# Ordering of the FFN evacuation scratch buffer in a hand-synchronised macaron transformer kernel (FFN, attention, FFN)

A Trainium2 kernel in raw Bass for eight cores, reviewed for correctness before it was run.

## The reference

~~~python
import numpy as np
import jax
import jax.numpy as jnp
def _softmax(x, axis=-1):
    return jax.nn.softmax(x, axis=axis)
def _gelu(x):
    return jax.nn.gelu(x, approximate=True)
def _silu(x):
    return jax.nn.silu(x)
def _sigmoid(x):
    return jax.nn.sigmoid(x)
def _layernorm(x, axis=-1, eps=1e-5):
    m = jnp.mean(x, axis=axis, keepdims=True)
    v = jnp.var(x, axis=axis, keepdims=True)
    return (x - m) / jnp.sqrt(v + eps)
def _scatter_add(tgt, idx, src, axis=0):
    return tgt.at[idx].add(src)
def _segment_sum(src, seg, n):
    return jax.ops.segment_sum(src, seg, n)
kernel_name = 'mk_macaron_d1_jaxref_1024_02a5f0'
def setup_inputs(seed: int = 0):
    np.random.seed(seed)
    _w = jnp.asarray
    def _L0_attn_setup():
        import jax, jax.numpy as jnp
        import numpy as np
        D_MODEL = 1024
        N_HEADS = 16
        HEAD_DIM = D_MODEL // N_HEADS
        key = jax.random.key(seed)
        ks = jax.random.split(key, 9)
        B, T = (2, 2048)
        s = 1.0 / np.sqrt(D_MODEL)
        x = jax.random.normal(ks[0], (B, T, D_MODEL), dtype=jnp.float32)
        Wq = jax.random.uniform(ks[1], (D_MODEL, D_MODEL), jnp.float32, -s, s)
        bq = jax.random.uniform(ks[2], (D_MODEL,), jnp.float32, -s, s)
        Wk = jax.random.uniform(ks[3], (D_MODEL, D_MODEL), jnp.float32, -s, s)
        bk = jax.random.uniform(ks[4], (D_MODEL,), jnp.float32, -s, s)
        Wv = jax.random.uniform(ks[5], (D_MODEL, D_MODEL), jnp.float32, -s, s)
        bv = jax.random.uniform(ks[6], (D_MODEL,), jnp.float32, -s, s)
        Wp = jax.random.uniform(ks[7], (D_MODEL, D_MODEL), jnp.float32, -s, s)
        bp = jax.random.uniform(ks[8], (D_MODEL,), jnp.float32, -s, s)
        return {'x': x, 'Wq': Wq, 'bq': bq, 'Wk': Wk, 'bk': bk, 'Wv': Wv, 'bv': bv, 'Wp': Wp, 'bp': bp}
    _L0_attn_in = _L0_attn_setup()
    def _L0_ffn_setup():
        import jax, jax.numpy as jnp
        import numpy as np
        E = 8
        K = 2
        D = 1024
        B, N = (4, 4096)
        DC = 512
        key = jax.random.key(seed)
        ks = jax.random.split(key, 6)
        x = jax.random.normal(ks[0], (B, N, D), jnp.float32)
        cond = jax.random.normal(ks[1], (B, N, DC), jnp.float32)
        mask = jnp.ones((B, N), jnp.float32)
        W_shared = jax.random.normal(ks[2], (D, D), jnp.float32) * 0.02
        W_expert = jax.random.normal(ks[3], (D, D), jnp.float32) * 0.02
        W_gate = jax.random.normal(ks[4], (D, E - 1), jnp.float32) * 0.02
        bias = jnp.zeros((D,), jnp.float32)
        return dict(x=x, cond=cond, mask=mask, W_shared=W_shared, W_expert=W_expert, W_gate=W_gate, bias=bias)
    _L0_ffn_in = _L0_ffn_setup()
    _d = {
        "L0_attn_x": _L0_attn_in["x"],
        "L0_attn_Wq": _L0_attn_in["Wq"],
        "L0_attn_bq": _L0_attn_in["bq"],
        "L0_attn_Wk": _L0_attn_in["Wk"],
        "L0_attn_bk": _L0_attn_in["bk"],
        "L0_attn_Wv": _L0_attn_in["Wv"],
        "L0_attn_bv": _L0_attn_in["bv"],
        "L0_attn_Wp": _L0_attn_in["Wp"],
        "L0_attn_bp": _L0_attn_in["bp"],
        "L0_ffn_cond": _L0_ffn_in["cond"],
        "L0_ffn_mask": _L0_ffn_in["mask"],
        "L0_ffn_W_shared": _L0_ffn_in["W_shared"],
        "L0_ffn_W_expert": _L0_ffn_in["W_expert"],
        "L0_ffn_W_gate": _L0_ffn_in["W_gate"],
        "L0_ffn_bias": _L0_ffn_in["bias"],
    }
    _x0 = _d["L0_attn_x"]
    _d["L0_attn_x"] = jax.random.normal(jax.random.fold_in(jax.random.key(seed), 1), (16, 2048, 1024), dtype=_x0.dtype)
    del _x0
    return _d
def reference(L0_attn_x, L0_attn_Wq, L0_attn_bq, L0_attn_Wk, L0_attn_bk, L0_attn_Wv, L0_attn_bv, L0_attn_Wp, L0_attn_bp, L0_ffn_cond, L0_ffn_mask, L0_ffn_W_shared, L0_ffn_W_expert, L0_ffn_W_gate, L0_ffn_bias):
    def _L0_attn_ref(x, Wq, bq, Wk, bk, Wv, bv, Wp, bp):
        import jax, jax.numpy as jnp
        import numpy as np
        D_MODEL = 1024
        N_HEADS = 16
        HEAD_DIM = D_MODEL // N_HEADS
        B, T, C = x.shape
        H, Dh = (N_HEADS, HEAD_DIM)
        q = (x @ Wq.T + bq).reshape(B, T, H, Dh).transpose(0, 2, 1, 3)
        k = (x @ Wk.T + bk).reshape(B, T, H, Dh).transpose(0, 2, 1, 3)
        v = (x @ Wv.T + bv).reshape(B, T, H, Dh).transpose(0, 2, 1, 3)
        scale = 1.0 / np.sqrt(Dh).astype(np.float32)
        att = jnp.einsum('bhqd,bhkd->bhqk', q, k) * scale
        causal = jnp.tril(jnp.ones((T, T), dtype=bool))
        att = jnp.where(causal[None, None], att, -jnp.inf)
        att = jax.nn.softmax(att, axis=-1)
        y = jnp.einsum('bhqk,bhkd->bhqd', att, v)
        y = y.transpose(0, 2, 1, 3).reshape(B, T, C)
        return y @ Wp.T + bp
    def _L0_ffn_ref(x, cond, mask, W_shared, W_expert, W_gate, bias):
        import jax, jax.numpy as jnp
        import numpy as np
        E = 8
        K = 2
        D = 1024
        B, N = (4, 4096)
        DC = 512
        b, n, d = x.shape
        T = b * n
        xf = x.reshape(T, d)
        scores = jax.nn.softmax(xf @ W_gate, axis=-1)
        expert_weights, _ = jax.lax.top_k(scores, K)
        expert_weights = expert_weights / expert_weights.sum(-1, keepdims=True)
        expert_indices = (jnp.arange(T * K) % E).reshape(T, K)
        te = expert_indices.reshape(-1)
        w = expert_weights.reshape(-1)
        capacity = K * T // E
        order = jnp.argsort(te, stable=True)
        sorted_e = te[order]
        hist = jnp.bincount(te, length=E)
        starts = jnp.concatenate([jnp.zeros((1,), hist.dtype), jnp.cumsum(hist)[:-1]])
        pos = jnp.arange(T * K) - starts[sorted_e]
        valid = pos < capacity
        dest = jnp.where(valid, sorted_e * capacity + pos, E * capacity)
        tok = order // K
        gathered = jnp.zeros((E * capacity + 1, d), x.dtype).at[dest].set(xf[tok])
        gathered = gathered[:-1]
        y = gathered @ W_expert.T
        contrib = w[order][:, None] * y[jnp.minimum(dest, E * capacity - 1)]
        moe_out = jnp.zeros((T, d), x.dtype).at[tok].add(jnp.where(valid[:, None], contrib, 0.0))
        shared = xf @ W_shared.T
        out = (shared + moe_out + bias).reshape(b, n, d)
        return out
    x = L0_attn_x
    x = x + 0.5 * _L0_ffn_ref(_layernorm(x, axis=-1), L0_ffn_cond, L0_ffn_mask, L0_ffn_W_shared, L0_ffn_W_expert, L0_ffn_W_gate, L0_ffn_bias)
    x = x + _L0_attn_ref(_layernorm(x, axis=-1), L0_attn_Wq, L0_attn_bq, L0_attn_Wk, L0_attn_bk, L0_attn_Wv, L0_attn_bv, L0_attn_Wp, L0_attn_bp)
    x = x + 0.5 * _L0_ffn_ref(_layernorm(x, axis=-1), L0_ffn_cond, L0_ffn_mask, L0_ffn_W_shared, L0_ffn_W_expert, L0_ffn_W_gate, L0_ffn_bias)
    return x
~~~

## The kernel before

This version failed with a data race:

~~~text
RaceCondition: Single-core race (core 0)
WRITE(JUNK) without proper synchronization with prior op READ(JUNK) which is DVE instruction #71, but this WRITE is only synchronized with DVE instructions through #70.
Prior Instruction I-10704 : DVE TensorScalarPtr out=[dt.float32@XC_set:[[4096, 128], [1, 512]]] in=[dt.float32@PSA_set:[[4096, 128], [1, 512]], 1, dt.float32@JUNK_set:[[512, 128], [1, 512]]] op0=AluOpType.mult reverse0=False op1=AluOpType.add reverse1=False apply_transpose=False is_tensor_scalar_addr=False is_scalar_tensor_tensor=True is_tensor_tensor_scan=False negate_second_output=False  update:S[v_ev]++1
Current Instruction I-10707 : DVE TensorScalarPtr out=[dt.float32@JUNK_set:[[512, 128], [1, 512]]] in=[dt.float32@PSA_set+1536:[[4096, 128], [1, 512]], dt.float32@GGATE_set:[[4, 128], [1, 1]], dt.float32@XC_set+512:[[4096, 128], [1, 512]]] op0=AluOpType.mult reverse0=False op1=AluOpType.add reverse1=False apply_transpose=False is_tensor_scalar_addr=False is_scalar_tensor_tensor=True is_tensor_tensor_scan=False negate_second_output=False  update:S[v_chain]++1
~~~

~~~python
import contextlib
import numpy as np
import concourse.bass as bass
import concourse.mybir as mybir
from concourse.bass_utils import run_bass_kernel_spmd
F32 = mybir.dt.float32
BF16 = mybir.dt.bfloat16
AF = mybir.ActivationFunctionType
ALU = mybir.AluOpType
AX = mybir.AxisListType
D = 1024
NH = 16
DH = 64
SEQ = 2048
NSEQ = 2
NCH = 4
NCHG = NSEQ * NCH
CH = 512
NT = 4
DCN = 8
HPN = 8
EPS = 1e-5
RS8 = 2.0 ** -1.5
def jp_count(c):
    return 2 * (c + 1)
def jp_before(g, hp):
    full = sum(HPN * jp_count(x % NCH) for x in range(g))
    return full + hp * jp_count(g % NCH)
class Chain:
    def __init__(self, eng, sem):
        self.eng, self.sem, self.n = eng, sem, 0
    def step(self, instr):
        instr.then_inc(self.sem, 1)
        self.n += 1
    def wait(self):
        if self.n:
            self.eng.wait_ge(self.sem, self.n)
def build_program():
    nc = bass.Bass("TRN2", target_bir_lowering=False)
    x_in = nc.dram_tensor("x", [NSEQ * SEQ, D], F32, kind="ExternalInput").ap()
    out = nc.dram_tensor("out", [NSEQ * SEQ, D], F32, kind="ExternalOutput").ap()
    wts = nc.dram_tensor("wts", [D, D], F32, kind="ExternalInput").ap()
    wte = nc.dram_tensor("wte", [D, D], F32, kind="ExternalInput").ap()
    wtq = nc.dram_tensor("wtq", [D, D], F32, kind="ExternalInput").ap()
    wtk = nc.dram_tensor("wtk", [D, D], F32, kind="ExternalInput").ap()
    wtv = nc.dram_tensor("wtv", [D, D], F32, kind="ExternalInput").ap()
    wtp = nc.dram_tensor("wtp", [D, D], F32, kind="ExternalInput").ap()
    wg = nc.dram_tensor("wg", [D, 7], F32, kind="ExternalInput").ap()
    b_q = nc.dram_tensor("b_q", [1, D], F32, kind="ExternalInput").ap()
    b_k = nc.dram_tensor("b_k", [1, D], F32, kind="ExternalInput").ap()
    b_v = nc.dram_tensor("b_v", [1, D], F32, kind="ExternalInput").ap()
    b_p = nc.dram_tensor("b_p", [1, D], F32, kind="ExternalInput").ap()
    b_f = nc.dram_tensor("b_f", [1, D], F32, kind="ExternalInput").ap()
    wscr = nc.dram_tensor("wscr", [3, 2, 128, DCN, 512], BF16, kind="Internal").ap()
    with contextlib.ExitStack() as st:
        def sb(name, shape, dt):
            return st.enter_context(nc.sbuf_tensor(name, shape, dt))
        def sem(name):
            return st.enter_context(nc.semaphore(name))
        WS_T = sb("WS_T", [128, DCN, D], BF16)
        WE_T = sb("WE_T", [128, DCN, D], BF16)
        WP_T = sb("WP_T", [128, DCN, D], BF16)
        WSTR = sb("WSTR", [128, 2, DCN, 512], BF16)
        WG = sb("WG", [128, DCN, 7], BF16)
        BQR = sb("BQR", [1, D], BF16)
        BKR = sb("BKR", [1, D], BF16)
        BVR = sb("BVR", [1, D], BF16)
        BF2 = sb("BF2", [1, D], BF16)
        BPR = sb("BPR", [1, D], BF16)
        TRI = sb("TRI", [128, 128], BF16)
        IDE = sb("IDE", [128, 128], BF16)
        ONESR = sb("ONESR", [1, 512], BF16)
        ONESB = sb("ONESB", [65, 64], BF16)
        ONES16 = sb("ONES16", [16, 128], BF16)
        I16F = sb("I16F", [16, 16], F32)
        BD = sb("BD", [128, DCN, 16], BF16)
        g_c = sem("g_const")
        d_b = sem("d_bias")
        d_stg = sem("d_stage")
        d_scr = sem("d_wscr")
        v_cast = sem("v_cast")
        v_bias = sem("v_bias")
        g_vb = sem("g_vb_ones")
        d_x = [sem("d_x%d" % t) for t in range(NT)]
        d_o = [sem("d_o%d" % t) for t in range(NT)]
        d_w = [sem("d_w%d" % i) for i in range(2)]
        d_ot = sem("d_ot")
        p_tr = sem("p_tr")
        p_ff = sem("p_ff")
        p_q = sem("p_q")
        p_k = sem("p_k")
        p_v = sem("p_v")
        p_nm = sem("p_nm")
        p_mh = sem("p_mh")
        p_s = sem("p_s")
        p_pv = sem("p_pv")
        p_r = sem("p_r")
        p_dl = sem("p_dl")
        v_ch = sem("v_chain")
        v_st = sem("v_st")
        v_ap = sem("v_ap")
        v_xt = sem("v_xt")
        v_gl = sem("v_gl")
        v_ev = sem("v_ev")
        v_q = sem("v_q")
        v_k = sem("v_k")
        v_vv = sem("v_vv")
        v_sq = sem("v_sq")
        v_dm = sem("v_dm")
        v_mb = sem("v_mb")
        v_mk = sem("v_mk")
        v_rb = sem("v_rb")
        v_ot = sem("v_ot")
        v_dl = sem("v_dl")
        a_ch = sem("a_chain")
        a_ln = sem("a_ln")
        a_ge = sem("a_ge")
        a_mb = sem("a_mb")
        a_ex = sem("a_ex")
        a_rg = sem("a_rg")
        with nc.sbuf_tensor("STG", [128, DCN, D], F32) as STG, \
             nc.sbuf_tensor("STGB", [128, DCN, D], BF16) as STGB, \
             nc.sbuf_tensor("BSTG", [1, 6, D], F32) as BSTG, \
             nc.sbuf_tensor("WGS", [128, DCN, 7], F32) as WGS:
            pass
        KT = sb("KT", [128, HPN, SEQ], BF16)
        VB = sb("VB", [128, 16, NH, 65], BF16)
        QT = sb("QT", [128, HPN, CH], BF16)
        XC = sb("XC", [128, NT, D], F32)
        XN = sb("XN", [128, 3, D], BF16)
        XNT = sb("XNT", [128, DCN, CH], BF16)
        OT = sb("OT", [128, HPN, CH], BF16)
        OTMP = sb("OTMP", [64, 512], BF16)
        PT = sb("PT", [128, 8, 512], BF16)
        JUNK = sb("JUNK", [128, 512], F32)
        SQS = sb("SQS", [128, 2, 512], BF16)
        RBB = sb("RBB", [64, 512], F32)
        SGR = sb("SGR", [65, 512], F32)
        RGB = sb("RGB", [65, 2, 512], BF16)
        BNS = sb("BNS", [128, NT, 12], F32)
        STAT = sb("STAT", [128, 6, NT], F32)
        SMW = sb("SMW", [128, NT, 4], F32)
        GD = sb("GD", [128, NT, 8], F32)
        GEX = sb("GEX", [128, NT, 8], F32)
        GW = sb("GW", [128, 13], F32)
        GC = sb("GC", [128, 8], F32)
        GGATE = sb("GGATE", [128, NT], F32)
        NRM = sb("NRM", [16, 8], F32)
        D16 = sb("D16", [16, 16], BF16)
        MBC = sb("MBC", [128, 16], F32)
        MBCC = sb("MBCC", [128, 1], F32)
        PSA = st.enter_context(nc.psum_tensor("PSA", [128, 4096], F32))
        def bank(b, w=512, off=0):
            return PSA[:, b * 512 + off: b * 512 + off + w]
        def off_of(c, j):
            return (j - 4 * c) * 128 if j >= 4 * c else 0
        def ln_n(g, ln, t):
            return 12 * g + 4 * ln + t
        def ff_n(g, ln, u):
            return 16 * g + (8 if ln == 2 else 0) + u
        def gt_n(g, ln, t):
            return 8 * g + (4 if ln == 2 else 0) + t
        def mask_n(g, hp, jp):
            return 2 * (HPN * g + hp) + (jp - 2 * (g % NCH))
        SCR = [(wtq, RS8), (wtk, RS8), (wtv, 1.0)]
        def gpsimd_program(e):
            ch = Chain(e, g_c)
            ch.step(e.memset(TRI[:, :], 0.0))
            ch.wait()
            ch.step(e.affine_select(out=TRI[:, :], in_=TRI[:, :], compare_op=ALU.is_gt,
                                    fill=1.0, base=0, pattern=[[-1, 128]], channel_multiplier=1))
            ch.wait()
            ch.step(e.memset(ONESR[:, :], 1.0))
            ch.wait()
            ch.step(e.memset(ONESB[64:65, :], 1.0))
            ch.wait()
            ch.step(e.memset(ONES16[:, :], 1.0))
            ch.wait()
            ch.step(e.memset(IDE[:, :], 0.0))
            ch.wait()
            ch.step(e.affine_select(out=IDE[:, :], in_=IDE[:, :], compare_op=ALU.not_equal,
                                    fill=1.0, base=0, pattern=[[-1, 128]], channel_multiplier=1))
            ch.wait()
            ch.step(e.memset(I16F[:, :], 0.0))
            ch.wait()
            ch.step(e.affine_select(out=I16F[:, :], in_=I16F[:, :], compare_op=ALU.not_equal,
                                    fill=1.0, base=0, pattern=[[-1, 16]], channel_multiplier=1))
            ch.wait()
            ch.step(e.memset(BD[:, :, :], 0.0))
            for dc in range(DCN):
                ch.wait()
                ch.step(e.memset(BD[0:64, dc, 2 * dc:2 * dc + 1], 1.0))
                ch.wait()
                ch.step(e.memset(BD[64:128, dc, 2 * dc + 1:2 * dc + 2], 1.0))
            ch.wait()
            e.wait_ge(v_cast, 6)
            e.wait_ge(d_scr, 16 * 6)
            e.memset(VB[:, :, :, 64:65], 1.0).then_inc(g_vb, 1)
        G_CONST = 26
        def sync_program(e):
            for i, b in enumerate((b_q, b_k, b_v, b_f, b_p)):
                e.dma_start(out=BSTG[0:1, i, :], in_=b).then_inc(d_b, 16)
            e.dma_start(out=WGS[:, :, :], in_=wg.rearrange("(c p) g -> p c g", p=128)).then_inc(d_b, 16)
            for i, src in enumerate((wts, wte, wtp, wtq, wtk, wtv)):
                if i:
                    e.wait_ge(v_cast, i)
                e.dma_start(out=STG[:, :, :],
                            in_=src.rearrange("(c p) o -> p c o", p=128)).then_inc(d_stg, 16)
                if i >= 3:
                    e.wait_ge(v_cast, i + 1)
                    for half in range(2):
                        e.dma_start(out=wscr[i - 3, half],
                                    in_=STGB[:, :, half * 512:(half + 1) * 512]).then_inc(d_scr, 16)
            e.wait_ge(d_scr, 16 * 6)
            e.wait_ge(g_vb, 1)
            for t in range(NT):
                e.dma_start(out=XC[:, t, :], in_=x_in[t * 128:(t + 1) * 128, :]).then_inc(d_x[t], 16)
            for g in range(NCHG):
                for hp in range(HPN):
                    e.wait_ge(v_ot, 16 * g + 2 * hp + 2)
                    e.dma_start(out=OT[64:128, hp, :], in_=OTMP[:, :]).then_inc(d_ot, 16)
                for t in range(NT):
                    base = g * CH + t * 128
                    e.wait_ge(v_ev, ff_n(g, 2, 2 * t + 1) + 1)
                    e.dma_start(out=out[base:base + 128, :], in_=XC[:, t, :]).then_inc(d_o[t], 16)
                    if g + 1 < NCHG:
                        e.wait_ge(d_o[t], 16 * (g + 1))
                        e.dma_start(out=XC[:, t, :],
                                    in_=x_in[base + CH:base + CH + 128, :]).then_inc(d_x[t], 16)
            for t in range(NT):
                e.wait_ge(d_o[t], 16 * NCHG)
        def tensor_program(e):
            e.wait_ge(g_c, G_CONST)
            e.wait_ge(v_bias, 6)
            def transposes(g, ln, t):
                n = ln_n(g, ln, t)
                slot = n % 3
                tb = (6 + t % 2) * 512
                e.wait_ge(v_ap, n + 1)
                if n >= 2:
                    e.wait_ge(v_xt, n - 1)
                for dc in range(DCN):
                    pv = PSA[:, tb + dc * 64:tb + dc * 64 + 64].bitcast(BF16)
                    i = e.transpose(pv, XN[:, slot, dc * 128:(dc + 1) * 128], IDE[:, :])
                i.then_inc(p_tr, 1)
            def ffn(g, ln):
                if ln == 0:
                    if g == 0:
                        e.wait_ge(v_cast, 6)
                    transposes(g, ln, 0)
                else:
                    e.wait_ge(v_dl, 4 * g + 4)
                    transposes(g, ln, 0)
                for u in range(8):
                    t, oh = divmod(u, 2)
                    bs, be = 2 * (u % 2), 2 * (u % 2) + 1
                    gb = 4 + t % 2
                    tl = slice(t * 128, (t + 1) * 128)
                    ohs = slice(oh * 512, (oh + 1) * 512)
                    e.wait_ge(v_xt, ln_n(g, ln, t) + 1)
                    if ff_n(g, ln, u) >= 2:
                        e.wait_ge(v_ev, ff_n(g, ln, u) - 1)
                    if oh == 0 and t >= 2:
                        e.wait_ge(v_gl, gt_n(g, ln, t - 2) + 1)
                    for dc in range(DCN):
                        e.matmul(bank(bs), XNT[:, dc, tl], WS_T[:, dc, ohs], start=(dc == 0), stop=False)
                    e.matmul(bank(bs), ONESR[0:1, 0:128], BF2[0:1, ohs], start=False, stop=True)
                    for dc in range(DCN):
                        i = e.matmul(bank(be), XNT[:, dc, tl], WE_T[:, dc, ohs],
                                     start=(dc == 0), stop=(dc == DCN - 1))
                    if oh == 0:
                        for dc in range(DCN):
                            i = e.matmul(bank(gb, 7, (t // 2) * 8), XNT[:, dc, tl], WG[:, dc, :],
                                         start=(dc == 0), stop=(dc == DCN - 1))
                    i.then_inc(p_ff, 1)
                    if oh == 0 and t + 1 < NT:
                        transposes(g, ln, t + 1)
            def qkv(g):
                e.wait_ge(v_xt, ln_n(g, 1, NT - 1) + 1)
                e.wait_ge(v_ev, ff_n(g, 0, 7) + 1)
                for hp in range(HPN):
                    sl = hp // 4
                    col = slice((hp % 4) * 128, (hp % 4 + 1) * 128)
                    if hp % 4 == 0:
                        e.wait_ge(d_w[sl], 16 * (3 * g + 1))
                    if hp >= 2:
                        e.wait_ge(v_q, 8 * g + hp - 1)
                    for dc in range(DCN):
                        e.matmul(bank(hp % 2), WSTR[:, sl, dc, col], XNT[:, dc, :],
                                 start=(dc == 0), stop=False)
                    e.matmul(bank(hp % 2), BQR[0:1, hp * 128:(hp + 1) * 128], ONESR[0:1, 0:512],
                             start=False, stop=True).then_inc(p_q, 1)
                for hp in range(HPN):
                    sl = hp // 4
                    col = slice((hp % 4) * 128, (hp % 4 + 1) * 128)
                    if hp % 4 == 0:
                        e.wait_ge(d_w[sl], 16 * (3 * g + 2))
                    if hp >= 2:
                        e.wait_ge(v_k, 8 * g + hp - 1)
                    for dc in range(DCN):
                        e.matmul(bank(2 + hp % 2), WSTR[:, sl, dc, col], XNT[:, dc, :],
                                 start=(dc == 0), stop=False)
                    e.matmul(bank(2 + hp % 2), BKR[0:1, hp * 128:(hp + 1) * 128], ONESR[0:1, 0:512],
                             start=False, stop=True).then_inc(p_k, 1)
                for t in range(NT):
                    pb = 4 + 2 * (t % 2)
                    tl = slice(t * 128, (t + 1) * 128)
                    if t == 0:
                        e.wait_ge(d_w[0], 16 * (3 * g + 3))
                        e.wait_ge(d_w[1], 16 * (3 * g + 3))
                    if t >= 2:
                        e.wait_ge(v_vv, 4 * g + t - 1)
                    for half in range(2):
                        for dc in range(DCN):
                            e.matmul(bank(pb + half), XNT[:, dc, tl], WSTR[:, half, dc, :],
                                     start=(dc == 0), stop=False)
                        i = e.matmul(bank(pb + half), ONESR[0:1, 0:128],
                                     BVR[0:1, half * 512:(half + 1) * 512], start=False, stop=True)
                    i.then_inc(p_v, 1)
            def norms(g):
                e.wait_ge(v_k, 8 * g + 8)
                for i in range(2):
                    for hp in range(HPN):
                        n = 16 * g + 8 * i + hp
                        e.wait_ge(v_sq, n + 1)
                        e.matmul(PSA[0:16, i * 512:(i + 1) * 512], BD[:, hp, :], SQS[:, hp % 2, :],
                                 start=(hp == 0), stop=(hp == HPN - 1)).then_inc(p_nm, 1)
                e.wait_ge(v_dm, g + 1)
                e.matmul(PSA[:, 1024:1040], ONES16[:, :], D16[:, :],
                         start=True, stop=True).then_inc(p_mh, 1)
            def scores(g, hp, jp):
                c = g % NCH
                n = jp_before(g, hp) + jp
                if n:
                    e.wait_ge(a_ex, n)
                for h in (2 * hp, 2 * hp + 1):
                    hb = 64 * (h % 2)
                    for j in (2 * jp, 2 * jp + 1):
                        off = off_of(c, j)
                        b = 2 * (h % 2) + (j % 2)
                        i = e.matmul(bank(b, 512 - off, off), KT[hb:hb + 64, hp, j * 128:(j + 1) * 128],
                                     QT[hb:hb + 64, hp, off:512], start=True, stop=True)
                i.then_inc(p_s, 1)
            def values(g, hp, jp):
                c = g % NCH
                kend = 4 * (c + 1)
                e.wait_ge(a_ex, jp_before(g, hp) + jp + 1)
                if jp >= 2 * c:
                    e.wait_ge(v_mk, mask_n(g, hp, jp) + 1)
                if jp == 0 and g + hp:
                    e.wait_ge(v_ot, 16 * g + 2 * hp)
                for h in (2 * hp, 2 * hp + 1):
                    for j in (2 * jp, 2 * jp + 1):
                        off = off_of(c, j)
                        sl = 4 * (h % 2) + (j % 4)
                        i = e.matmul(PSA[0:65, (4 + h % 2) * 512 + off:(5 + h % 2) * 512],
                                     VB[:, j, h, :], PT[:, sl, off:512],
                                     start=(j == 0), stop=(j == kend - 1))
                i.then_inc(p_pv, 1)
            def recips(g, hp):
                for h in (2 * hp, 2 * hp + 1):
                    n = 16 * g + h
                    e.wait_ge(a_rg, n + 1)
                    if n >= 2:
                        e.wait_ge(v_rb, n - 1)
                    e.matmul(PSA[0:64, (6 + h % 2) * 512:(7 + h % 2) * 512], ONESB[64:65, :],
                             RGB[64:65, h % 2, :], start=True, stop=True).then_inc(p_r, 1)
            def attention(g):
                e.wait_ge(v_mb, g + 1)
                e.wait_ge(v_vv, 4 * g + 4)
                if g == 0:
                    e.wait_ge(g_vb, 1)
                JP = jp_count(g % NCH)
                for hp in range(HPN):
                    scores(g, hp, 0)
                    if hp:
                        recips(g, hp - 1)
                    for jp in range(1, JP):
                        scores(g, hp, jp)
                        values(g, hp, jp - 1)
                    values(g, hp, JP - 1)
                recips(g, HPN - 1)
            def delta(g):
                e.wait_ge(v_ot, 16 * g + 16)
                e.wait_ge(d_ot, 16 * (8 * g + 8))
                for t in range(NT):
                    pb = 2 * (t % 2)
                    tl = slice(t * 128, (t + 1) * 128)
                    if t >= 2:
                        e.wait_ge(v_dl, 4 * g + t - 1)
                    for half in range(2):
                        for hp in range(DCN):
                            e.matmul(bank(pb + half), OT[:, hp, tl],
                                     WP_T[:, hp, half * 512:(half + 1) * 512],
                                     start=(hp == 0), stop=False)
                        i = e.matmul(bank(pb + half), ONESR[0:1, 0:128],
                                     BPR[0:1, half * 512:(half + 1) * 512], start=False, stop=True)
                    i.then_inc(p_dl, 1)
            for g in range(NCHG):
                ffn(g, 0)
                for t in range(NT):
                    transposes(g, 1, t)
                qkv(g)
                norms(g)
                attention(g)
                delta(g)
                ffn(g, 2)
        def vector_program(e):
            ch = Chain(e, v_ch)
            def dep(instr):
                ch.step(instr)
            e.wait_ge(d_b, 16 * 6)
            e.tensor_scalar_mul(BQR[0:1, :], BSTG[0:1, 0, :], RS8).then_inc(v_bias, 1)
            e.tensor_scalar_mul(BKR[0:1, :], BSTG[0:1, 1, :], RS8).then_inc(v_bias, 1)
            e.tensor_copy(BVR[0:1, :], BSTG[0:1, 2, :]).then_inc(v_bias, 1)
            e.tensor_scalar_mul(BF2[:, :], BSTG[0:1, 3, :], 0.5).then_inc(v_bias, 1)
            e.tensor_copy(BPR[:, :], BSTG[0:1, 4, :]).then_inc(v_bias, 1)
            e.tensor_copy(WG[:, :, :], WGS[:, :, :]).then_inc(v_bias, 1)
            for i, (dst, scale) in enumerate(((WS_T, 0.5), (WE_T, 0.5), (WP_T, 1.0),
                                              (STGB, RS8), (STGB, RS8), (STGB, 1.0))):
                e.wait_ge(d_stg, 16 * (i + 1))
                if i > 3:
                    e.wait_ge(d_scr, 32 * (i - 3))
                e.tensor_scalar_mul(dst[:, :, :], STG[:, :, :], scale).then_inc(v_cast, 1)
            def stats(g, ln, t):
                if ln == 0:
                    e.wait_ge(d_x[t], 16 * (g + 1))
                elif ln == 1:
                    e.wait_ge(v_ev, ff_n(g, 0, 2 * t + 1) + 1)
                else:
                    e.wait_ge(v_dl, 4 * g + t + 1)
                e.bn_stats(BNS[:, t, 0:6], XC[:, t, 0:512])
                dep(e.bn_stats(BNS[:, t, 6:12], XC[:, t, 512:1024]))
                mvt = BNS[:, t, 1:12:3]
                vvt = BNS[:, t, 2:12:3]
                ch.wait()
                dep(e.tensor_mul(SMW[:, t, :], mvt, mvt))
                ch.wait()
                dep(e.scalar_tensor_tensor(SMW[:, t, :], SMW[:, t, :], 256.0, vvt, ALU.mult, ALU.add))
                ch.wait()
                dep(e.tensor_reduce(STAT[:, 5, t:t + 1], SMW[:, t, :], axis=AX.X, op=ALU.add))
                dep(e.tensor_reduce(STAT[:, 0, t:t + 1], mvt, axis=AX.X, op=ALU.add))
                ch.wait()
                dep(e.tensor_scalar_mul(STAT[:, 0, t:t + 1], STAT[:, 0, t:t + 1], 0.25))
                ch.wait()
                dep(e.tensor_mul(STAT[:, 1, t:t + 1], STAT[:, 0, t:t + 1], STAT[:, 0, t:t + 1]))
                ch.wait()
                dep(e.scalar_tensor_tensor(STAT[:, 2, t:t + 1], STAT[:, 5, t:t + 1], 1.0 / 1024.0,
                                           STAT[:, 1, t:t + 1], ALU.mult, ALU.subtract))
                ch.wait()
                e.tensor_scalar(STAT[:, 2, t:t + 1], STAT[:, 2, t:t + 1], EPS, None,
                                ALU.add).then_inc(v_st, 1)
            def apply_ln(g, ln, t):
                n = ln_n(g, ln, t)
                e.wait_ge(a_ln, n + 1)
                if n >= 3:
                    e.wait_ge(p_tr, n - 2)
                e.tensor_scalar(XN[:, n % 3, :], XC[:, t, :], STAT[:, 0, t:t + 1], STAT[:, 4, t:t + 1],
                                ALU.subtract, ALU.mult).then_inc(v_ap, 1)
            def copy_xnt(g, ln, t):
                n = ln_n(g, ln, t)
                tb = (6 + t % 2) * 512
                e.wait_ge(p_tr, n + 1)
                if t == 0:
                    if ln == 1:
                        e.wait_ge(p_ff, ff_n(g, 0, 7) + 1)
                    elif ln == 2:
                        e.wait_ge(p_v, 4 * g + 4)
                    elif g:
                        e.wait_ge(p_ff, ff_n(g - 1, 2, 7) + 1)
                e.tensor_copy(XNT[:, :, t * 128:(t + 1) * 128],
                              PSA[:, tb:tb + 512].bitcast(BF16).rearrange(
                                  "p (c f) -> p c f", c=DCN)).then_inc(v_xt, 1)
            def gate(g, ln, t):
                gv = bank(4 + t % 2, 7, (t // 2) * 8)
                n = gt_n(g, ln, t)
                e.wait_ge(p_ff, ff_n(g, ln, 2 * t) + 1)
                ch.wait()
                dep(e.tensor_reduce(GC[:, 0:1], gv, axis=AX.X, op=ALU.max))
                ch.wait()
                e.tensor_scalar(GD[:, t, 0:7], gv, GC[:, 0:1], None, ALU.subtract).then_inc(v_gl, 1)
                e.wait_ge(a_ge, n + 1)
                dep(e.tensor_reduce(GC[:, 1:2], GEX[:, t, 0:7], axis=AX.X, op=ALU.add))
                dep(e.tensor_single_scalar(GW[:, 0:7], GD[:, t, 0:7], 0.0, ALU.is_equal))
                ch.wait()
                dep(e.tensor_sub(GW[:, 0:7], GEX[:, t, 0:7], GW[:, 0:7]))
                ch.wait()
                dep(e.tensor_reduce(GC[:, 2:3], GW[:, 0:7], axis=AX.X, op=ALU.max))
                ch.wait()
                dep(e.tensor_scalar(GC[:, 3:4], GC[:, 2:3], 1.0, None, ALU.add))
                dep(e.reciprocal(GC[:, 5:6], GC[:, 1:2]))
                ch.wait()
                dep(e.tensor_mul(GC[:, 4:5], GC[:, 3:4], GC[:, 5:6]))
                ch.wait()
                dep(e.reciprocal(GC[:, 6:7], GC[:, 4:5]))
                ch.wait()
                dep(e.tensor_mul(GGATE[:, t:t + 1], GC[:, 4:5], GC[:, 6:7]))
                ch.wait()
            def evac(g, ln, u):
                t, oh = divmod(u, 2)
                bs, be = 2 * (u % 2), 2 * (u % 2) + 1
                ohs = slice(oh * 512, (oh + 1) * 512)
                e.wait_ge(p_ff, ff_n(g, ln, u) + 1)
                ch.wait()
                dep(e.scalar_tensor_tensor(JUNK[:, :], bank(be), GGATE[:, t:t + 1], XC[:, t, ohs],
                                           ALU.mult, ALU.add))
                ch.wait()
                i = e.scalar_tensor_tensor(XC[:, t, ohs], bank(bs), 1.0, JUNK[:, :], ALU.mult, ALU.add)
                i.then_inc(v_ev, 1)
            def ffn(g, ln):
                for t in range(3):
                    apply_ln(g, ln, t)
                copy_xnt(g, ln, 0)
                for u in range(8):
                    t, oh = divmod(u, 2)
                    if oh == 0 and t + 1 < NT:
                        copy_xnt(g, ln, t + 1)
                        if t == 0:
                            apply_ln(g, ln, 3)
                    if oh == 0:
                        gate(g, ln, t)
                    evac(g, ln, u)
                    if oh == 1:
                        if ln == 0:
                            stats(g, 1, t)
                        elif g + 1 < NCHG:
                            stats(g + 1, 0, t)
            def qkv(g):
                c = g % NCH
                for hp in range(HPN):
                    e.wait_ge(p_q, 8 * g + hp + 1)
                    e.tensor_copy(QT[:, hp, :], bank(hp % 2)).then_inc(v_q, 1)
                for hp in range(HPN):
                    e.wait_ge(p_k, 8 * g + hp + 1)
                    e.tensor_copy(KT[:, hp, c * 512:(c + 1) * 512], bank(2 + hp % 2)).then_inc(v_k, 1)
                if g == 0:
                    e.wait_ge(g_vb, 1)
                for t in range(NT):
                    pb = 4 + 2 * (t % 2)
                    e.wait_ge(p_v, 4 * g + t + 1)
                    e.tensor_copy(VB[:, c * 4 + t, :, 0:64],
                                  PSA[:, pb * 512:(pb + 2) * 512].rearrange(
                                      "p (h v) -> p h v", h=16)).then_inc(v_vv, 1)
            def norms(g):
                c = g % NCH
                e.wait_ge(v_q, 8 * g + 8)
                e.wait_ge(v_k, 8 * g + 8)
                for i in range(2):
                    for hp in range(HPN):
                        n = 16 * g + 8 * i + hp
                        src = QT[:, hp, :] if i == 0 else KT[:, hp, c * 512:(c + 1) * 512]
                        if n >= 2:
                            e.wait_ge(p_nm, n - 1)
                        e.tensor_mul(SQS[:, hp % 2, :], src, src).then_inc(v_sq, 1)
                e.wait_ge(p_nm, 16 * g + 16)
                dep(e.reduce_max(NRM[:, 0:1], PSA[0:16, 0:512], axis=AX.X))
                dep(e.reduce_max(NRM[:, 1:2], PSA[0:16, 512:1024], axis=AX.X))
                ch.wait()
                if c == 0:
                    dep(e.tensor_copy(NRM[:, 2:3], NRM[:, 1:2]))
                else:
                    dep(e.tensor_tensor(NRM[:, 2 + c % 2:3 + c % 2], NRM[:, 2 + (c + 1) % 2:3 + (c + 1) % 2],
                                        NRM[:, 1:2], ALU.max))
                ch.wait()
                dep(e.tensor_add(NRM[:, 4:5], NRM[:, 0:1], NRM[:, 2 + c % 2:3 + c % 2]))
                ch.wait()
                e.tensor_scalar(D16[:, :], I16F[:, :], NRM[:, 4:5], -0.55,
                                ALU.mult, ALU.mult).then_inc(v_dm, 1)
                e.wait_ge(a_mb, g + 1)
                e.tensor_reduce(MBCC[:, :], MBC[:, :], axis=AX.X, op=ALU.min).then_inc(v_mb, 1)
            def masks(g, hp, jp):
                c = g % NCH
                e.wait_ge(a_ex, jp_before(g, hp) + jp + 1)
                for h in (2 * hp, 2 * hp + 1):
                    for j in (2 * jp, 2 * jp + 1):
                        off = off_of(c, j)
                        sl = 4 * (h % 2) + (j % 4)
                        i = e.tensor_mul(PT[:, sl, off:off + 128], PT[:, sl, off:off + 128], TRI[:, :])
                i.then_inc(v_mk, 1)
            def finalize(g, hp):
                for h in (2 * hp, 2 * hp + 1):
                    n = 16 * g + h
                    e.wait_ge(p_r, n + 1)
                    if n:
                        e.wait_ge(v_ot, n)
                    e.tensor_copy(RBB[:, :], PSA[0:64, (6 + h % 2) * 512:(7 + h % 2) * 512]).then_inc(v_rb, 1)
                    e.wait_ge(v_rb, n + 1)
                    o = PSA[0:64, (4 + h % 2) * 512:(5 + h % 2) * 512]
                    if h % 2 == 0:
                        e.tensor_tensor(OT[0:64, hp, :], o, RBB[:, :], ALU.mult).then_inc(v_ot, 1)
                    else:
                        if g + hp:
                            e.wait_ge(d_ot, 16 * (8 * g + hp))
                        e.tensor_tensor(OTMP[:, :], o, RBB[:, :], ALU.mult).then_inc(v_ot, 1)
            def attention(g):
                c = g % NCH
                JP = jp_count(c)
                for hp in range(HPN):
                    if hp:
                        finalize(g, hp - 1)
                    for jp in range(2 * c, JP):
                        masks(g, hp, jp)
                finalize(g, HPN - 1)
            def delta(g):
                for t in range(NT):
                    pb = 2 * (t % 2)
                    e.wait_ge(p_dl, 4 * g + t + 1)
                    e.tensor_add(XC[:, t, 0:512], XC[:, t, 0:512], bank(pb))
                    e.tensor_add(XC[:, t, 512:1024], XC[:, t, 512:1024], bank(pb + 1)).then_inc(v_dl, 1)
                    stats(g, 2, t)
            for t in range(NT):
                stats(0, 0, t)
            for g in range(NCHG):
                ffn(g, 0)
                for t in range(NT):
                    apply_ln(g, 1, t)
                    copy_xnt(g, 1, t)
                qkv(g)
                norms(g)
                attention(g)
                delta(g)
                ffn(g, 2)
        def scalar_program(e):
            ch = Chain(e, a_ch)
            def lnexp(g, ln, t):
                n = ln_n(g, ln, t)
                e.wait_ge(v_st, n + 1)
                ch.step(e.activation(STAT[:, 3, t:t + 1], STAT[:, 2, t:t + 1], AF.Ln))
                ch.wait()
                e.activation(STAT[:, 4, t:t + 1], STAT[:, 3, t:t + 1], AF.Exp, scale=-0.5).then_inc(a_ln, 1)
            def ffn(g, ln):
                for t in range(NT):
                    e.wait_ge(v_gl, gt_n(g, ln, t) + 1)
                    e.activation(GEX[:, t, 0:7], GD[:, t, 0:7], AF.Exp).then_inc(a_ge, 1)
                    if ln == 0:
                        lnexp(g, 1, t)
                    elif g + 1 < NCHG:
                        lnexp(g + 1, 0, t)
            def stream(g, i):
                if i >= 4:
                    e.wait_ge(p_k, 8 * g + (4 if i == 4 else 8))
                elif i >= 2:
                    e.wait_ge(p_q, 8 * g + (4 if i == 2 else 8))
                elif g:
                    e.wait_ge(p_v, 4 * g)
                if g == 0 and i == 0:
                    e.wait_ge(d_scr, 16 * 6)
                e.dma_start(out=WSTR[:, i % 2, :, :], in_=wscr[i // 2, i % 2]).then_inc(d_w[i % 2], 16)
            def exps(g, hp, jp):
                n = jp_before(g, hp) + jp
                e.wait_ge(p_s, n + 1)
                if n >= 2:
                    e.wait_ge(p_pv, n - 1)
                o = PT.rearrange("p (a b) f -> p a b f", a=2)[:, :, 2 * (jp % 2):2 * (jp % 2) + 2, :]
                i = PSA[:, 0:2048].rearrange("p (a b c) -> p a b c", a=2, b=2)
                e.activation(o, i, AF.Exp, bias=MBCC[:, :]).then_inc(a_ex, 1)
            def recips(g, hp):
                for h in (2 * hp, 2 * hp + 1):
                    e.wait_ge(p_pv, jp_before(g, hp + 1))
                    if 16 * g + h >= 2:
                        e.wait_ge(p_r, 16 * g + h - 1)
                    ch.step(e.activation(SGR[64:65, 0:512], PSA[64:65, (4 + h % 2) * 512:(5 + h % 2) * 512], AF.Ln))
                    ch.wait()
                    e.activation(RGB[64:65, h % 2, :], SGR[64:65, 0:512], AF.Exp, scale=-1.0).then_inc(a_rg, 1)
            for t in range(NT):
                lnexp(0, 0, t)
            for g in range(NCHG):
                ffn(g, 0)
                for i in range(6):
                    stream(g, i)
                e.wait_ge(p_mh, g + 1)
                e.copy(MBC[:, :], PSA[:, 1024:1040]).then_inc(a_mb, 1)
                e.wait_ge(v_mb, g + 1)
                for hp in range(HPN):
                    for jp in range(jp_count(g % NCH)):
                        exps(g, hp, jp)
                    recips(g, hp)
                for t in range(NT):
                    lnexp(g, 2, t)
                ffn(g, 2)
        with nc.Block() as block:
            block.tensor(tensor_program)
            block.vector(vector_program)
            block.scalar(scalar_program)
            block.sync(sync_program)
            block.gpsimd(gpsimd_program)
    return nc
_NC_CACHE = {}
def _get_nc():
    if "nc" not in _NC_CACHE:
        _NC_CACHE["nc"] = build_program()
    return _NC_CACHE["nc"]
def run_sharded(x_full, weights):
    n = 8
    nc = _get_nc()
    wT = {k: np.ascontiguousarray(np.asarray(v, dtype=np.float32).T) for k, v in (
        ("wts", weights["L0_ffn_W_shared"]), ("wte", weights["L0_ffn_W_expert"]),
        ("wtq", weights["L0_attn_Wq"]), ("wtk", weights["L0_attn_Wk"]),
        ("wtv", weights["L0_attn_Wv"]), ("wtp", weights["L0_attn_Wp"]))}
    common = dict(wT)
    common["wg"] = np.ascontiguousarray(np.asarray(weights["L0_ffn_W_gate"], dtype=np.float32))
    for nm, key in (("b_q", "L0_attn_bq"), ("b_k", "L0_attn_bk"), ("b_v", "L0_attn_bv"),
                    ("b_p", "L0_attn_bp"), ("b_f", "L0_ffn_bias")):
        common[nm] = np.ascontiguousarray(np.asarray(weights[key], dtype=np.float32).reshape(1, D))
    x_full = np.asarray(x_full, dtype=np.float32)
    in_maps = []
    for i in range(n):
        m = dict(common)
        m["x"] = np.ascontiguousarray(x_full[2 * i:2 * i + 2].reshape(NSEQ * SEQ, D))
        in_maps.append(m)
    res = run_bass_kernel_spmd(nc, in_maps, core_ids=list(range(n)))
    outs = [np.asarray(r["out"]).reshape(NSEQ, SEQ, D) for r in res.results]
    return np.concatenate(outs, axis=0)
def kernel(**inputs):
    return run_sharded(inputs["L0_attn_x"], inputs)
~~~

## The change

The FFN evacuation runs two VectorE operations per half-row: the gated expert product plus the residual goes into the scratch tile `JUNK`, then the shared product is added and written back to `XC`. The change makes each new write of `JUNK` wait on `v_ev` for the previous evacuation, so that its last reader has finished. The gate value needs no further wait there, because `gate` already ends with one. Everything else, including attention with hand-placed semaphores, stays as it was.

~~~diff
--- before.py
+++ after.py
@@ -500,9 +500,10 @@
                 t, oh = divmod(u, 2)
                 bs, be = 2 * (u % 2), 2 * (u % 2) + 1
                 ohs = slice(oh * 512, (oh + 1) * 512)
                 e.wait_ge(p_ff, ff_n(g, ln, u) + 1)
-                ch.wait()
+                if ff_n(g, ln, u):
+                    e.wait_ge(v_ev, ff_n(g, ln, u))
                 dep(e.scalar_tensor_tensor(JUNK[:, :], bank(be), GGATE[:, t:t + 1], XC[:, t, ohs],
                                            ALU.mult, ALU.add))
                 ch.wait()
                 i = e.scalar_tensor_tensor(XC[:, t, ohs], bank(bs), 1.0, JUNK[:, :], ALU.mult, ALU.add)
~~~

## The check

The check is the build for the chip, then a run in the instruction-level simulator with its race detector on. The run must end, and the outputs must be finite and agree with the reference within bounds. The ways it can end:

A. it passes
B. a data race: two accesses to the same memory (SBUF, PSUM or DRAM) that nothing orders, a PSUM bank conflict among them
C. a semaphore race: a wait that different increments can meet, or an increment or clear that is not ordered with a wait and can change what the wait sees
D. deadlock or hang: instructions wait on each other for ever, whether the build finds the cycle, the simulator stops, or the run times out
E. NaN or inf turns up in an output or on the way
F. wrong values: finite, but they differ from the reference by more than the check allows
G. a read of memory that was never written or still holds another tile's data, or an access out of bounds
H. the build refuses the kernel: no space, an operand or instruction that the hardware rules do not allow, or a check of the builder such as low-precision accumulation
I. the chip stops the program with an error

## The review, before the run

**The changed code.** `evac` number k = `ff_n(g, ln, u)` now waits `v_ev >= k` when k > 0. `v_ev` rises once per evacuation, on the instruction that reads `JUNK`, so the wait covers evacuations 0 to k-1. At u=1 it is `v_ev >= 1`, which is exactly DVE #71, the reader in the old report. Across phases `ff_n` runs 0..7, 8..15, 16.. in program order, so the count never skips and cannot block.

The removed `ch.wait()` also covered `GGATE`. `gate` ends with `dep(e.tensor_mul(GGATE...))` and `ch.wait()`, so RAW on `GGATE` stays ordered for both halves. The `ch.wait()` between the two evacuation operations remains. `XC` was ordered earlier by `d_x` or `v_dl` in `stats`.

**FFN, found safe.**
- Banks 0-3: PE waits `v_ev >= ff_n-1`, so evacuation u-2 has left its bank pair.
- Gate banks 4/5: for t >= 2, PE waits `v_gl` of t-2; t < 2 is covered by `v_xt`.
- `XN` has three slots against `p_tr >= n-2`. Transpose banks 6/7 are held by `v_xt >= n-1`.
- `GC`, `GW`, `BNS`, `SMW` and `STAT` are held by the chain, `a_ge`, `a_ln` and `v_st`.
- The `XC` reload follows `v_ev`, then `d_o[t]`.

**QKV and norms, found safe.**
- `WSTR` halves: `p_q` at 4/8, `p_k` at 4/8, and `p_v` across chunks.
- `SQS` waits `p_nm >= n-1`. `D16`, `MBC` and `MBCC` pass through `v_dm`, `p_mh`, `a_mb` and `v_mb`.
- The constants count is 10 + 16 = 26 = `G_CONST`.
- Tensors over the freed staging memory follow `v_cast` and `d_scr`.

**Attention.**
- Score banks: `a_ex >= n`. `PT`: `p_pv >= n-1`, with masks through `v_mk`.
- `RBB` is single and is written again only after `wait_ge(v_ot, n)`, an explicit same-engine WAR wait. `OTMP` waits on `d_ot`.
- `RGB` has two slots against `p_r >= 16*g+h-1`.

**Least trusted: `SGR` in ScalarE's `recips`.** It is one buffer, written for every head by `ch.step(e.activation(SGR[64:65, 0:512], ..., AF.Ln))`. It is read by `e.activation(RGB[64:65, h % 2, :], SGR[64:65, 0:512], AF.Exp, ...)`, which increments `a_rg`, not the chain.

Take g=0, hp=0:
- h=0: Ln writes `SGR`, the chain wait follows, and Exp reads `SGR`.
- h=1: the wait `p_pv >= jp_before(0, 1) = 2` was already met before h=0. The `p_r` wait is skipped because 1 < 2. Ln then writes `SGR` again.

The newest ACT instruction ordered before this write is the h=0 Ln, through `ch.wait()`. The h=0 Exp that reads `SGR` comes after it and nothing waits for it.

Later odd heads are no better. With n = 16g+2hp+1, the wait is `p_r >= n-1`, which covers matmuls through index n-2. That index is the last head of the previous pair, not head n-1. Even heads are safe, since this pair's `p_pv` follows PE's `recips(g, hp-1)`, which waited for both earlier `a_rg` counts.

This matches the reported `JUNK` hazard: same engine, WAR, with the chain reaching only the instruction before the reader. The detector did not accept issue order on DVE. The Ln-to-Exp chain wait shows that the code does not rely on it on ACT either. The old run stopped at DVE #72, before any attention, so it gives no evidence about `SGR`.

**Numerics and liveness.** The gate is s·(1/s) = 1, as the reference's renormalised top-2 with one shared expert matrix gives. The bias −0.55·(max q² + max k²) bounds the scores from above, and exps stay in range. Stale score columns read by the wide Exp were written earlier and are not used. The waits of PE, ACT, DVE and sync advance in attention without a cycle. Allocations match the version that already built.

Chances: A 17, B 74, C 1, D 2, E 1, F 2, G 1, H 1, I 1.

Forecast: B

## The result

The version failed with a data race.

~~~text
RaceCondition: Single-core race (core 0)
WRITE(SGR) without proper synchronization with prior op READ(SGR) which is Activation instruction #31, but this WRITE is only synchronized with Activation instructions through #30.
Prior Instruction I-17048 : ACT Activation out=[dt.bfloat16@RGB_set+65536:[[1024, 1], [1, 512]]] in=[dt.float32@SGR_set+32768:[[512, 1], [1, 512]], 0, -1, 0] func=ActivationFunctionType.Exp  update:S[a_rg]++1
Current Instruction I-17050 : ACT Activation out=[dt.float32@SGR_set+32768:[[512, 1], [1, 512]]] in=[dt.float32@PSA_set+264704:[[4096, 1], [1, 512]], 0, 1, 0] func=ActivationFunctionType.Ln  update:S[a_chain]++1
~~~

## The repair

A later version passed the same check. Against the failing version:

~~~diff
--- before.py
+++ after.py
@@ -660,6 +660,8 @@
                     e.wait_ge(p_pv, jp_before(g, hp + 1))
                     if 16 * g + h >= 2:
                         e.wait_ge(p_r, 16 * g + h - 1)
+                    if g + h:
+                        e.wait_ge(a_rg, 16 * g + h)
                     ch.step(e.activation(SGR[64:65, 0:512], PSA[64:65, (4 + h % 2) * 512:(5 + h % 2) * 512], AF.Ln))
                     ch.wait()
                     e.activation(RGB[64:65, h % 2, :], SGR[64:65, 0:512], AF.Exp, scale=-1.0).then_inc(a_rg, 1)
~~~

## Why

**The fault.** It lies in ScalarE's `recips`, which the change did not touch. `SGR` is one buffer, and every head writes row 64 of it with `ch.step(e.activation(SGR[64:65, 0:512], ..., AF.Ln))`. After a `ch.wait()` the Exp reads it and ends in `.then_inc(a_rg, 1)`. The Exp is not a step of the chain, and the last chain wait before the next head's Ln is the one in front of the Exp, so it does not cover the Exp. The next head's Ln overwrites `SGR`, and for odd heads nothing waits for the Exp that reads it.

**The trip.** Counting ScalarE instructions in code order, with DMA starts counted and waits not:
- `lnexp(0, 0, t)` for four `t` gives 8.
- `ffn(0, 0)` gives 12, to 20.
- Six `stream` DMAs reach 26 and `e.copy` reaches 27.
- Two `exps` (`jp_count(0)` is 2) reach 29.
- Head 0 is then Ln #30 and Exp #31, and head 1's Ln is #32.

The message names a reader #31 and an order that reaches only #30, which fits.

The addresses agree. `RGB_set+65536` is 64·1024, so slot 0 and an even head. `PSA_set+264704` is 64·4096 + 5·512, so bank 5 and an odd head. One number, 17049, lies between I-17048 and I-17050. That fits the single `p_pv` wait that head 1 issues.

**The order at head 1, g=0.** The wait `p_pv >= jp_before(0, 1)` = 2 was already passed at head 0. The `p_r` wait is skipped because 16·0+1 < 2. The latest ScalarE completion that the queue has waited for is Ln #30, through `ch.wait()` before Exp #31. The write of `SGR` is therefore unordered against the read by #31.

**Other heads, by reading.** For a later odd head n the wait `p_r >= n-1` covers the matmuls through n-2, and so the Exps through n-2, but not Exp n-1. Even heads were already ordered: this pair's last `p_pv` increment follows TensorE's `recips` of the pair before, which waited on `a_rg` for both earlier heads. The failing run shows only the first odd head.

**The repair.** The lines are `if g + h:` and `e.wait_ge(a_rg, 16 * g + h)`. Each head adds exactly one to `a_rg`, on the Exp itself. Before head n, a value of n therefore means that Exps 0 to n-1 have completed. This is a real order between the read and the overwrite, so it cures the fault rather than hiding it. It cannot block, since all those Exps come earlier in the same queue. The guard leaves out only the very first head, which has no earlier reader. For even heads the wait is redundant.

**What has nothing to do with it.** The edited lines in `evac` concern `JUNK`. They did their work as far as this run shows: all eight evacuations of `ffn(0, 0)` come before the attention phase, and no `JUNK` report appeared. The passing version keeps them. The `SGR` code is the same in the version before the change, whose run stopped at the `JUNK` race, before any attention.

**Not settled.** The failing run shows nothing after its stop. That no further race lay behind it rests on the passing run of the repaired version. Whether a second `SGR` slot with a suitable wait would also pass is not run.

## On a chip

This is not shown either way. The Trainium skill's page "ScalarE: Activation LUTs" says that back-to-back ACTIVATEs overlap by about 93 ns, and its page "PSUM — Partial Sum Buffer" says that the ScalarE queue is strict FIFO; the second speaks against a later write overtaking an earlier read of the same elements, but no measurement of such an overwrite on ScalarE is given. If it did overtake, the Exp would take the next head's logarithm and scale one head's output wrongly, which is read off the code.

## The review in hindsight

The review was right in letter, buffer and trip. The deciding step was to ask which semaphore the reader increments: it "increments `a_rg`, not the chain". It then worked the h=1 waits with numbers, finding `p_pv` already met and `p_r` "skipped because 1 < 2". Its conclusion that the newest ordered ScalarE instruction is the h=0 Ln is what the tool prints as "only synchronized with Activation instructions through #30".

It also used the earlier report properly. It took from it that issue order on DVE does not satisfy the detector, and it noted that the run had stopped before attention and so cleared nothing there. It also noted that `RBB` has an explicit `wait_ge(v_ot, n)` before its next write; setting `SGR` beside `RBB` in that way is a step a reader could take.

The part on later odd heads goes beyond what the failing run shows, but it follows from the code. No real flaw appears in the steps that carried the forecast.

## What to carry to other kernels

When one race on a reused scratch buffer is repaired, look for the same shape on every other engine: a writer in a chain, a reader that signals another semaphore, and a next writer none of whose waits covers that reader. For each single-slot buffer, name the semaphore that its last reader increments and find a wait or an explicit drain that covers that reader before the next write, even on the same engine. Work the first trips with numbers, since guards such as `if 16 * g + h >= 2` skip waits there. A run that stopped at its first race says nothing about code that it had not reached.
